# Second attention layer: clearing of the maxima rows moved from the sync DMA queue to the gpsimd DMA queue

A Trainium2 kernel in raw Bass, reviewed for correctness before it was run.

## The reference

~~~python
import numpy as np
import jax
import jax.numpy as jnp
def _softmax(x, axis=-1):
    return jax.nn.softmax(x, axis=axis)
def _gelu(x):
    return jax.nn.gelu(x, approximate=True)
def _silu(x):
    return jax.nn.silu(x)
def _sigmoid(x):
    return jax.nn.sigmoid(x)
def _layernorm(x, axis=-1, eps=1e-05):
    m = jnp.mean(x, axis=axis, keepdims=True)
    v = jnp.var(x, axis=axis, keepdims=True)
    return (x - m) / jnp.sqrt(v + eps)
def _scatter_add(tgt, idx, src, axis=0):
    return tgt.at[idx].add(src)
def _segment_sum(src, seg, n):
    return jax.ops.segment_sum(src, seg, n)
kernel_name = 'mk_decoder_postln_d1_seqx_r8_bb0b5a'
def setup_inputs(seed: int=0):
    np.random.seed(seed)
    _w = jnp.asarray
    def _rec_inputs():
        import jax
        import jax.numpy as jnp
        _rk = jax.random.key(seed)
        x = 7.22e-05 + 1 * jax.random.normal(jax.random.fold_in(_rk, 1), (16, 128, 128), jnp.float32)
        _lenS = 128 - jax.random.randint(jax.random.fold_in(_rk, 7), (16,), 0, max(1, 128 // 4) + 1, jnp.int32)
        _lenS2 = 128 - jax.random.randint(jax.random.fold_in(_rk, 8), (16,), 0, max(1, 128 // 4) + 1, jnp.int32)
        _ctx_1024P = jax.random.normal(jax.random.fold_in(_rk, 11), (16, 16, 128), jnp.float32)
        _ctx_1024c = jax.random.dirichlet(jax.random.fold_in(_rk, 511), 0.3 * jnp.ones((16,), jnp.float32), (16, 128))
        _ctx_1024t = jnp.einsum('bsk,bkd->bsd', _ctx_1024c, _ctx_1024P)
        _ctx_1024t = _ctx_1024t * jax.lax.rsqrt(jnp.mean(jnp.square(_ctx_1024t)) + 1e-12) * 0.953939
        ctx_1024 = 4.13588e-05 + 0.999923 * (_ctx_1024t + 0.3 * jax.random.normal(jax.random.fold_in(_rk, 611), (16, 128, 128), jnp.float32))
        return (x, ctx_1024)
    x, ctx_1024 = _rec_inputs()
    def _L0_attn_setup():
        import jax, jax.numpy as jnp
        import numpy as np
        import math
        B, S, D, H = (1, 256, 128, 16)
        HD = D // H
        SCALE = 1.0 / math.sqrt(HD)
        ENT = 0.5
        DECAY = 0.1
        SUP = 0.3
        EPS = 1e-05
        def _heads(x):
            b, s, _ = x.shape
            return x.reshape(b, s, H, HD).transpose(0, 2, 1, 3)
        key = jax.random.key(seed)
        ks = jax.random.split(key, 24)
        def w(k, shape, s=0.02):
            return jax.random.normal(k, shape, dtype=jnp.float32) * s
        return {'hidden_states': jax.random.normal(ks[0], (B, S, D), dtype=jnp.float32), 'Wq': w(ks[1], (D, D)), 'bq': jnp.zeros((D,), jnp.float32), 'Wk': w(ks[2], (D, D)), 'bk': jnp.zeros((D,), jnp.float32), 'Wv': w(ks[3], (D, D)), 'bv': jnp.zeros((D,), jnp.float32), 'Wo': w(ks[4], (D, D)), 'bo': jnp.zeros((D,), jnp.float32), 'Weq': w(ks[5], (D, D), 0.002), 'beq': jnp.zeros((D,), jnp.float32), 'Wek': w(ks[6], (D, D), 0.002), 'bek': jnp.zeros((D,), jnp.float32), 'amp_w': w(ks[7], (H, D)), 'amp_b': jnp.zeros((H,), jnp.float32), 'ph_w': w(ks[8], (H, D)), 'ph_b': jnp.zeros((H,), jnp.float32), 'mix_w': w(ks[9], (H, HD, HD)), 'mix_b': jnp.zeros((H, HD), jnp.float32), 'ln_g': jnp.ones((D,), jnp.float32), 'ln_b': jnp.zeros((D,), jnp.float32)}
    _L0_attn_all = _L0_attn_setup()
    _L0_attn_in = {k: v for k, v in _L0_attn_all.items() if k in ('Wq', 'bq', 'Wk', 'bk', 'Wv', 'bv', 'Wo', 'bo', 'Weq', 'beq', 'Wek', 'bek', 'amp_w', 'amp_b', 'ph_w', 'ph_b', 'mix_w', 'mix_b', 'ln_g', 'ln_b')}
    del _L0_attn_all
    def _L0_xattn_setup():
        import jax, jax.numpy as jnp
        import numpy as np
        B, L, D, H = (4, 256, 128, 16)
        HD = D // H
        key = jax.random.key(seed)
        ks = jax.random.split(key, 11)
        s = 1.0 / np.sqrt(D)
        return {'query': jax.random.normal(ks[0], (B, L, D), jnp.float32), 'key': jax.random.normal(ks[1], (B, L, D), jnp.float32), 'value': jax.random.normal(ks[2], (B, L, D), jnp.float32), 'Wq': jax.random.normal(ks[3], (D, D), jnp.float32) * s, 'bq': jnp.zeros((D,), jnp.float32), 'Wk': jax.random.normal(ks[4], (D, D), jnp.float32) * s, 'bk': jnp.zeros((D,), jnp.float32), 'Wv': jax.random.normal(ks[5], (D, D), jnp.float32) * s, 'bv': jnp.zeros((D,), jnp.float32), 'Wo': jax.random.normal(ks[6], (D, D), jnp.float32) * s, 'bo': jnp.zeros((D,), jnp.float32)}
    _L0_xattn_all = _L0_xattn_setup()
    _L0_xattn_in = {k: v for k, v in _L0_xattn_all.items() if k in ('Wq', 'bq', 'Wk', 'bk', 'Wv', 'bv', 'Wo', 'bo')}
    del _L0_xattn_all
    def _L0_ffn_setup():
        import jax, jax.numpy as jnp
        import numpy as np
        N_EXPERTS = 16
        TOP_K = 4
        HIDDEN = 128
        INTER = 64
        B, S = (2, 128)
        key = jax.random.key(seed)
        k1, k2, k3, k4, k5 = jax.random.split(key, 5)
        return {'hidden_states': jax.random.normal(k1, (B, S, HIDDEN), dtype=jnp.float32), 'gate_w': jax.random.normal(k2, (N_EXPERTS, HIDDEN), dtype=jnp.float32) * 0.02, 'w1': jax.random.normal(k3, (N_EXPERTS, HIDDEN, INTER), dtype=jnp.float32) * 0.02, 'w3': jax.random.normal(k4, (N_EXPERTS, HIDDEN, INTER), dtype=jnp.float32) * 0.02, 'w2': jax.random.normal(k5, (N_EXPERTS, INTER, HIDDEN), dtype=jnp.float32) * 0.02}
    _L0_ffn_all = _L0_ffn_setup()
    _L0_ffn_in = {k: v for k, v in _L0_ffn_all.items() if k in ('gate_w', 'w1', 'w3', 'w2')}
    del _L0_ffn_all
    return {'x': x, 'ctx_1024': ctx_1024, 'L0_attn_Wq': _L0_attn_in['Wq'], 'L0_attn_bq': _L0_attn_in['bq'], 'L0_attn_Wk': _L0_attn_in['Wk'], 'L0_attn_bk': _L0_attn_in['bk'], 'L0_attn_Wv': _L0_attn_in['Wv'], 'L0_attn_bv': _L0_attn_in['bv'], 'L0_attn_Wo': _L0_attn_in['Wo'], 'L0_attn_bo': _L0_attn_in['bo'], 'L0_attn_Weq': _L0_attn_in['Weq'], 'L0_attn_beq': _L0_attn_in['beq'], 'L0_attn_Wek': _L0_attn_in['Wek'], 'L0_attn_bek': _L0_attn_in['bek'], 'L0_attn_amp_w': _L0_attn_in['amp_w'], 'L0_attn_amp_b': _L0_attn_in['amp_b'], 'L0_attn_ph_w': _L0_attn_in['ph_w'], 'L0_attn_ph_b': _L0_attn_in['ph_b'], 'L0_attn_mix_w': _L0_attn_in['mix_w'], 'L0_attn_mix_b': _L0_attn_in['mix_b'], 'L0_attn_ln_g': _L0_attn_in['ln_g'], 'L0_attn_ln_b': _L0_attn_in['ln_b'], 'L0_xattn_Wq': _L0_xattn_in['Wq'], 'L0_xattn_bq': _L0_xattn_in['bq'], 'L0_xattn_Wk': _L0_xattn_in['Wk'], 'L0_xattn_bk': _L0_xattn_in['bk'], 'L0_xattn_Wv': _L0_xattn_in['Wv'], 'L0_xattn_bv': _L0_xattn_in['bv'], 'L0_xattn_Wo': _L0_xattn_in['Wo'], 'L0_xattn_bo': _L0_xattn_in['bo'], 'L0_ffn_gate_w': _L0_ffn_in['gate_w'], 'L0_ffn_w1': _L0_ffn_in['w1'], 'L0_ffn_w3': _L0_ffn_in['w3'], 'L0_ffn_w2': _L0_ffn_in['w2']}
def reference(x, ctx_1024, L0_attn_Wq, L0_attn_bq, L0_attn_Wk, L0_attn_bk, L0_attn_Wv, L0_attn_bv, L0_attn_Wo, L0_attn_bo, L0_attn_Weq, L0_attn_beq, L0_attn_Wek, L0_attn_bek, L0_attn_amp_w, L0_attn_amp_b, L0_attn_ph_w, L0_attn_ph_b, L0_attn_mix_w, L0_attn_mix_b, L0_attn_ln_g, L0_attn_ln_b, L0_xattn_Wq, L0_xattn_bq, L0_xattn_Wk, L0_xattn_bk, L0_xattn_Wv, L0_xattn_bv, L0_xattn_Wo, L0_xattn_bo, L0_ffn_gate_w, L0_ffn_w1, L0_ffn_w3, L0_ffn_w2):
    import jax
    import jax.numpy as jnp
    def _L0_attn_ref(hidden_states, Wq, bq, Wk, bk, Wv, bv, Wo, bo, Weq, beq, Wek, bek, amp_w, amp_b, ph_w, ph_b, mix_w, mix_b, ln_g, ln_b):
        import jax, jax.numpy as jnp
        import numpy as np
        import math
        B, S, D, H = (1, 256, 128, 16)
        HD = D // H
        SCALE = 1.0 / math.sqrt(HD)
        ENT = 0.5
        DECAY = 0.1
        SUP = 0.3
        EPS = 1e-05
        def _heads(x):
            b, s, _ = x.shape
            return x.reshape(b, s, H, HD).transpose(0, 2, 1, 3)
        hs = hidden_states
        b, s, _ = hs.shape
        q = _heads(hs @ Wq.T + bq)
        k = _heads(hs @ Wk.T + bk)
        v = _heads(hs @ Wv.T + bv)
        scores = jnp.einsum('bhqd,bhkd->bhqk', q, k) * SCALE
        eq = _heads(hs @ Weq.T + beq)
        ek = _heads(hs @ Wek.T + bek)
        pos = jnp.arange(s)
        decay = jnp.exp(-DECAY * jnp.abs(pos[:, None] - pos[None, :]).astype(jnp.float32))
        esc = jnp.einsum('bhqd,bhkd->bhqk', eq, ek) * (1.0 / math.sqrt(HD)) * decay
        attn = jax.nn.softmax(scores + ENT * esc, axis=-1)
        amps = jax.nn.sigmoid(hs @ amp_w.T + amp_b)
        phases = jnp.tanh(hs @ ph_w.T + ph_b) * math.pi
        a = amps.transpose(0, 2, 1)[..., None]
        p = phases.transpose(0, 2, 1)[..., None]
        sup = jnp.einsum('bhsd,hod->bhso', v, mix_w) + mix_b[None, :, None, :]
        mixed = v + SUP * a * jnp.cos(p) * sup + SUP * a * jnp.sin(p) * jnp.roll(sup, 1, axis=-1)
        ctx = jnp.einsum('bhqk,bhkd->bhqd', attn, mixed)
        ctx = ctx.transpose(0, 2, 1, 3).reshape(b, s, D)
        out = ctx @ Wo.T + bo
        res = hs + out
        mu = jnp.mean(res, axis=-1, keepdims=True)
        var = jnp.mean((res - mu) ** 2, axis=-1, keepdims=True)
        return (res - mu) * jax.lax.rsqrt(var + EPS) * ln_g + ln_b
    def _L0_xattn_ref(query, key, value, Wq, bq, Wk, bk, Wv, bv, Wo, bo):
        import jax, jax.numpy as jnp
        import numpy as np
        B, L, D, H = (4, 256, 128, 16)
        HD = D // H
        b = query.shape[0]
        Q = query @ Wq.T + bq
        K = key @ Wk.T + bk
        V = value @ Wv.T + bv
        Q = Q.reshape(b, -1, H, HD).transpose(0, 2, 1, 3)
        K = K.reshape(b, -1, H, HD).transpose(0, 2, 1, 3)
        V = V.reshape(b, -1, H, HD).transpose(0, 2, 1, 3)
        energy = jnp.einsum('bhqd,bhkd->bhqk', Q, K) / jnp.sqrt(jnp.float32(HD))
        attn = jax.nn.softmax(energy, axis=-1)
        x = jnp.einsum('bhqk,bhkd->bhqd', attn, V)
        x = x.transpose(0, 2, 1, 3).reshape(b, -1, D)
        return x @ Wo.T + bo
    def _L0_ffn_ref(hidden_states, gate_w, w1, w3, w2):
        import jax, jax.numpy as jnp
        import numpy as np
        N_EXPERTS = 16
        TOP_K = 4
        HIDDEN = 128
        INTER = 64
        B, S = (2, 128)
        b, s, h = hidden_states.shape
        x = hidden_states.reshape(-1, h)
        logits = jnp.einsum('th,eh->te', x, gate_w)
        probs = jax.nn.softmax(logits, axis=-1)
        topk_w, topk_idx = jax.lax.top_k(probs, TOP_K)
        topk_w = topk_w / jnp.sum(topk_w, axis=-1, keepdims=True)
        one_hot = (topk_idx[..., None] == jnp.arange(N_EXPERTS)).astype(topk_w.dtype)
        scores = jnp.einsum('tk,tke->te', topk_w, one_hot)
        g = jnp.einsum('th,ehi->tei', x, w1)
        u = jnp.einsum('th,ehi->tei', x, w3)
        act = jax.nn.silu(g) * u
        expert_out = jnp.einsum('tei,eih->teh', act, w2)
        out = jnp.einsum('teh,te->th', expert_out, scores)
        return out.reshape(b, s, h)
    x = _layernorm(x + _L0_attn_ref(x, L0_attn_Wq, L0_attn_bq, L0_attn_Wk, L0_attn_bk, L0_attn_Wv, L0_attn_bv, L0_attn_Wo, L0_attn_bo, L0_attn_Weq, L0_attn_beq, L0_attn_Wek, L0_attn_bek, L0_attn_amp_w, L0_attn_amp_b, L0_attn_ph_w, L0_attn_ph_b, L0_attn_mix_w, L0_attn_mix_b, L0_attn_ln_g, L0_attn_ln_b), axis=-1)
    x = _layernorm(x + _L0_xattn_ref(x, ctx_1024, ctx_1024, L0_xattn_Wq, L0_xattn_bq, L0_xattn_Wk, L0_xattn_bk, L0_xattn_Wv, L0_xattn_bv, L0_xattn_Wo, L0_xattn_bo), axis=-1)
    x = _layernorm(x + _L0_ffn_ref(x, L0_ffn_gate_w, L0_ffn_w1, L0_ffn_w3, L0_ffn_w2), axis=-1)
    return x
_drawn_inputs = setup_inputs
def setup_inputs(seed=0):
    import zlib
    import numpy as np
    out = dict(_drawn_inputs(seed))
    spreads = {'L0_attn_bq': (0.0, 0.8),
     'L0_attn_bk': (0.0, 0.8),
     'L0_attn_bv': (0.0, 0.8),
     'L0_attn_bo': (0.0, 0.1),
     'L0_attn_beq': (0.0, 0.8),
     'L0_attn_bek': (0.0, 0.8),
     'L0_attn_amp_b': (0.0, 0.8),
     'L0_attn_ph_b': (0.0, 0.8),
     'L0_attn_mix_b': (0.0, 0.8),
     'L0_attn_ln_g': (1.0, 0.2),
     'L0_attn_ln_b': (0.0, 0.1),
     'L0_xattn_bq': (0.0, 0.378),
     'L0_xattn_bk': (0.0, 0.8),
     'L0_xattn_bv': (0.0, 0.1),
     'L0_xattn_bo': (0.0, 0.1)}
    factors = {'L0_attn_Wq': 8.0,
     'L0_attn_Wk': 8.0,
     'L0_attn_Wv': 8.0,
     'L0_attn_Wo': 5.644,
     'L0_attn_Weq': 8.0,
     'L0_attn_Wek': 8.0,
     'L0_attn_amp_w': 8.0,
     'L0_attn_ph_w': 8.0,
     'L0_attn_mix_w': 8.0,
     'L0_ffn_gate_w': 8.0,
     'L0_ffn_w1': 8.0,
     'L0_ffn_w3': 8.0,
     'L0_ffn_w2': 8.0}
    for name, (base, spread) in spreads.items():
        noise = np.random.default_rng([zlib.crc32(name.encode()), seed]).standard_normal(out[name].shape)
        drawn = base * np.exp(spread * noise) if base else spread * noise
        out[name] = jnp.asarray(drawn.astype(out[name].dtype))
    for name, factor in factors.items():
        out[name] = (out[name] * factor).astype(out[name].dtype)
    return out
~~~

## The kernel before

This version passed the check below.

Parts that the change does not touch are left out, as marked.

~~~python
import math
from contextlib import ExitStack
import concourse.bass as bass
from concourse import mybir
F32 = mybir.dt.float32
BF16 = mybir.dt.bfloat16
U8 = mybir.dt.uint8
ACT = mybir.ActivationFunctionType
ALU = mybir.AluOpType
AX = mybir.AxisListType
NB = 16
S = 128
D = 128
H = 16
HD = D // H
NE = 16
INTER = 64
TOPK = 4
EPS = 1e-5
SCALE = 1.0 / math.sqrt(HD)
ENT = 0.5
DECAY = 0.1
SUP = 0.3
GH = 4
NG = H // GH
NM = NG // 2
Q_PART = (0, 1, 2, 0, 1, 0)
K_PART = (2, 1, 0, 1, 0, 0)
NP = len(Q_PART)
R = NP * HD
MAX_ROWS = slice(64, 64 + H)
KC = NE * INTER // 128
TC = 512
NCH = NB * S // TC
WQ, WEQ, WK, WEK, WV, WO, XQ, XK, XV, XO = range(10)
VSZ = 2 * D + 2 * H
# ... lines 37 to 46 left out
class Batch2(Batch):
    def __init__(self, quad, k):
        super().__init__(quad * 2 + k // 2, k % 2)
        self.quad, self.buf = quad, k
    def back(self, lag):
        k = self.buf - lag
        return Batch2(self.quad + k // 4, k % 4)
def slot_batch(n):
# ... lines 55 to 60 left out
def build(nc, a, k, out):
    with ExitStack() as ctx:
        def sb(name, shape, dt=F32):
            return ctx.enter_context(nc.sbuf_tensor(name, shape, dt))
        def sem(name):
            return ctx.enter_context(nc.semaphore(name))
# ... lines 67 to 113 left out
        stk = [sb(f"stk{p}", [128, 2, H, 2, S], BF16) for p in range(2)]
        stk2 = [stk[k % 2][:].rearrange("p a h u t -> p a (h u t)")[:, :, k // 2 * H * S:k // 2 * H * S + H * S]
                .rearrange("p a (h t) -> p a h t", t=S) for k in range(4)]
        scr1 = nc.dram_tensor("parts1_dram", (NB, 2, NP, 128, 2, S), BF16, kind="Internal").ap()
        scr2 = nc.dram_tensor("parts2_dram", (NB, 2, NP, 128, S), BF16, kind="Internal").ap()
        by_part = [parts[p][:].rearrange("p a c u t -> p (a c) u t") for p in range(2)]
        HIGH, MIDDLE, LOWEST = slice(0, 6, 5), slice(1, 5, 3), slice(2, 4)
# ... lines 121 to 151 left out
        shares_dram = nc.dram_tensor("shares_dram", (2, NE, NB // 2 * S), F32, kind="Internal").ap()
# ... lines 153 to 165 left out
        bank = [ctx.enter_context(nc.psum_tensor(f"bank{i}", [128, 512], F32)) for i in range(8)]
# ... lines 167 to 178 left out
        pe_set = sem("pe_set")
        dve_set = sem("dve_set")
        act_set = sem("act_set")
        gate_step = sem("gate_step")
        pool_set = sem("pool_set")
        stored = sem("stored")
        class Layer:
            def __init__(self, n, kinds):
                self.kinds = kinds
                self.stack_step = 16 * 2
                self.spill_step = 16 * 5
                self.proj_done = sem(f"proj_done{n}")
                self.proj_ev = sem(f"proj_ev{n}")
                self.ent_ev = sem(f"ent_ev{n}")
                self.high = sem(f"high{n}")
                self.rest = sem(f"rest{n}")
                self.mid = sem(f"mid{n}")
                self.low = sem(f"low{n}")
                self.spilled = [sem(f"spilled{n}{p}") for p in range(2)]
                self.stacked = [sem(f"stacked{n}{p}") for p in range(4 * n)]
                self.ent_scores = sem(f"ent_scores{n}")
                self.scores = sem(f"scores{n}")
                self.picked = sem(f"picked{n}")
                self.maxed = sem(f"maxed{n}")
                self.top_t = sem(f"top_t{n}")
                self.top_t_ev = sem(f"top_t_ev{n}")
                self.shifted = sem(f"shifted{n}")
                self.exped = sem(f"exped{n}")
                self.turned = sem(f"turned{n}")
                self.turned_ev = sem(f"turned_ev{n}")
                self.v_ready = sem(f"v_ready{n}")
                self.v_step = sem(f"v_step{n}")
                self.pv = sem(f"pv{n}")
                self.pv_ev = sem(f"pv_ev{n}")
                self.o_tok = sem(f"o_tok{n}")
                self.normed = sem(f"normed{n}")
                self.norm_step = sem(f"norm_step{n}")
                self.o_t = sem(f"o_t{n}")
                self.o_t_ev = sem(f"o_t_ev{n}")
                self.o_out = sem(f"o_out{n}")
                self.tail = sem(f"tail{n}")
                self.var_eps = sem(f"var_eps{n}")
                self.rstd = sem(f"rstd{n}")
        L1, L2 = Layer(1, slice(0, 2)), Layer(2, slice(0, 1))
        zeroed = [sem("zeroed0"), sem("zeroed1")]
        ones_in = sem("ones_in")
        cleared = sem("cleared")
        max_row = [sem("max_row0"), sem("max_row1")]
        TAIL1, TAIL2 = 3, 5
        root = [sem("root0"), sem("root1")]
        root_step = [sem("root_step0"), sem("root_step1")]
        centre = sem("centre")
        gain = sem("gain")
        summed = sem("summed")
        sum_stats = sem("sum_stats")
        sum_mv = sem("sum_mv")
        turn1 = sem("turn1")
        turn1_ev = sem("turn1_ev")
        x1_out = sem("x1_out")
        v2_mm = sem("v2_mm")
        v2_ready = sem("v2_ready")
        xb2 = sem("xb2")
        turn2 = sem("turn2")
        turn2_ev = sem("turn2_ev")
        shares_out = sem("shares_out")
        shared = [sem(f"shared{kk}") for kk in range(KC)]
        route_mm = sem("route_mm")
        route = sem("route")
        route_exp = sem("route_exp")
        route_t = sem("route_t")
        route_ev = sem("route_ev")
        gate_mm = sem("gate_mm")
        up_mm = sem("up_mm")
        silu = sem("silu")
        glu = sem("glu")
        weighted = sem("weighted")
        down = sem("down")
        ftail = sem("ftail")
        fst = sem("fst")
        inner_g = sem("inner_g")
        frs = sem("frs")
        FT = 10
        PE_QK, PE_BIAS, PE_W, PE_MIX, PE_SUP, PE_VSZ, PE_C = 1, 2, 5, 6, 10, 10, 26
        PE_V2 = PE_C + 4
        PE_X = (3, 7, 8, 9)
        DV_BIAS, DV_QK, DV_COLS, DV_MIX, DV_SUP, DV_WALL = 2, 6, 11, 12, 24, 28
        DV_END = DV_WALL + NB
        X_BANK, C_BANK = (4, 5, 7, 4), (5, 7, 4, 5)
        RT_STEPS = 22
        UP_BANK = (2, 3, 6)
        E_BANK = (2, 5)
        S2_BANK = (0, 5)
        block = ctx.enter_context(nc.Block())
        @block.sync
        def _(sp):
            sp.dma_start(ident[:], k["ident"]).then_inc(in_const, 16)
            def load_x(c, done):
                sp.dma_start(x_tok[:, 4 * c:4 * c + 4, :],
                             a["x"][4 * c:4 * c + 4].rearrange("b t d -> t b d")).then_inc(done, 16)
            names = ["L0_attn_Wq", "L0_attn_Weq", "L0_attn_Wk", "L0_attn_Wek", "L0_attn_Wv",
                     "L0_attn_Wo", "L0_xattn_Wq", "L0_xattn_Wk", "L0_xattn_Wv", "L0_xattn_Wo"]
            for i, n in enumerate(names):
                sp.dma_start(wn[:, i, :], a[n]).then_inc(in_qk if i < 4 else in_w, 16)
                if i == 3:
                    load_x(0, in_x0)
            for c in range(1, 4):
                load_x(c, in_x)
            for c in range(4):
                sp.dma_start(c_tok[:, 4 * c:4 * c + 4, :],
                             a["ctx_1024"][4 * c:4 * c + 4].rearrange("b t d -> t b d")).then_inc(in_c, 16)
            def load_ffn():
                sp.dma_start(w1[:].rearrange("p (e i) -> p e i", e=NE),
                             a["L0_ffn_w1"].rearrange("e h i -> h e i")).then_inc(in_ffn, 16)
                sp.dma_start(w3[:].rearrange("p (e i) -> p e i", e=NE),
                             a["L0_ffn_w3"].rearrange("e h i -> h e i")).then_inc(in_ffn, 16)
                sp.dma_start(w2[:], a["L0_ffn_w2"].rearrange("(c e) i h -> (e i) c h", e=2)).then_inc(in_ffn, 16)
            def spill(L, b):
                sp.wait_ge(L.low, b.n + 1)
                if L is L1:
                    src = by_part[b.par].rearrange("p k u t -> p k (u t)")
                    dst = scr1[bass.ds(b.n, 1)].rearrange("b a s p u t -> p (b a) s (u t)")
                else:
                    src = by_part[b.par][:, :, 0, :]
                    dst = scr2[bass.ds(b.n, 1)].rearrange("b a s p t -> p (b a) s t")
                for side in range(2):
                    sp.dma_start(dst[:, side, 0:3], src[:, 3 * side:3 * side + 3]).then_inc(L.spilled[b.par], 16)
                    sp.dma_start(dst[:, side, 3:5], src[:, 4 * side:4 * side + 2]).then_inc(L.spilled[b.par], 16)
                sp.dma_start(dst[:, :, 5], src[:, HIGH]).then_inc(L.spilled[b.par], 16)
            def stack1(b, half):
                if half == 0:
                    sp.wait_ge(L1.spilled[b.par], b.pair * L1.spill_step + L1.spill_step)
                if not isinstance(b.n, int) or b.n >= 2:
                    sp.wait_ge(L1.scores, NG * b.n - NG - NM + NM * half)
                src = scr1[bass.ds(b.n, 1)].rearrange("b a s (f h) u t -> a (b s f) h (u t)", h=H)
                dst = stk[b.par][:].rearrange("p a h u t -> p a h (u t)")
                at = H // 2 * half
                for side in range(2):
                    sp.dma_start(dst[0:R, side, at:at + H // 2], src[side, :, at:at + H // 2]
                                 ).then_inc(L1.stacked[2 * b.par + half], 16)
            def stack2(b, half):
                if half == 0:
                    sp.wait_ge(L2.spilled[b.par], b.pair * L2.spill_step + L2.spill_step)
                if not isinstance(b.n, int) or b.n >= 4:
                    sp.wait_ge(L2.shifted, NG * b.n - 4 * NG + NM + NM * half)
                else:
                    sp.wait_ge(L1.scores, NG * NB - (NG if b.n == 0 else 0))
                src = scr2[bass.ds(b.n, 1)].rearrange("b a s (f h) t -> (b s f) a h t", h=H)
                at = H // 2 * half
                sp.dma_start(stk2[b.buf][0:R, :, at:at + H // 2], src[:, :, at:at + H // 2]
                             ).then_inc(L2.stacked[2 * b.buf + half], 16)
            def clear_maxima(b):
                sp.wait_ge(L2.shifted, NG * b.n - 3 * NG)
                sp.dma_start(stk2[b.buf][MAX_ROWS, 0].rearrange("p h t -> p (h t)").bitcast(F32), k["zeros"]
                             ).then_inc(cleared, 16)
            def pair1(p):
                for par in range(2):
                    b = Batch(p, par)
                    if b.back(-1).live:
                        spill(L1, b.back(-1))
                    if isinstance(p, int) and p == 0:
                        sp.wait_ge(zeroed[par], 1)
                    stack1(b, 0)
                    stack1(b, 1)
            for par in range(2):
                sp.wait_ge(zeroed[par], 1)
                sp.dma_start(stk[par][MAX_ROWS, 1].rearrange("p h u t -> p (h u t)").bitcast(F32)
                             .rearrange("p (k n) -> p k n", k=2),
                             k["own_row"].unsqueeze(1).broadcast_to([H, 2, H * S // 2])).then_inc(ones_in, 16)
            spill(L1, Batch(0, 0))
            pair1(0)
            load_ffn()
            with sp.Fori(1, NB // 2 - 1) as p:
                pair1(p)
            pair1(NB // 2 - 1)
            def quad2(q):
                for i4 in range(4):
                    b = Batch2(q, i4)
                    stack2(b, 0)
                    stack2(b, 1)
                    if not isinstance(b.n, int) or b.n >= 4:
                        clear_maxima(b)
                    if b.back(-1).live:
                        spill(L2, b.back(-1))
            spill(L2, Batch2(0, 0))
            quad2(0)
            with sp.Fori(1, 3) as q:
                quad2(q)
            quad2(3)
            def spill_shares(half):
                sp.wait_ge(route_ev, half + 1)
                sp.dma_start(shares_dram[half].rearrange("e (b t) -> (e b) t", t=S), shares_t[:, half, :]
                             ).then_inc(shares_out, 16)
                sp.wait_ge(shares_out, half * 16 + 16)
            def load_share(c, kk):
                if c >= 1:
                    sp.wait_ge(weighted, (c - 1) * KC + kk + 1)
                at = TC * (c % 2)
                for e in range(2):
                    sp.dma_start(share[kk][INTER * e:INTER * e + INTER, :],
                                 shares_dram[c // 2, 2 * kk + e, at:at + TC].unsqueeze(0).broadcast_to([INTER, TC])
                                 ).then_inc(shared[kk], 16)
            def store(c):
                sp.wait_ge(ftail, c * FT + FT)
                sp.dma_start(out[c * 4:c * 4 + 4].rearrange("b t d -> t b d"), fout[:]).then_inc(stored, 16)
            spill_shares(0)
            sp.wait_ge(L2.shifted, NG * NB)
            for c in range(NCH):
                for kk in range(KC):
                    load_share(c, kk)
                if c == 1:
                    spill_shares(1)
                if c >= 1:
                    store(c - 1)
            store(NCH - 1)
            sp.wait_ge(stored, 16 * NCH)
        @block.gpsimd
        def _(pool):
            def rows(dst, src):
                n = src.shape[0]
                pool.dma_start(dst, src.unsqueeze(0).broadcast_to([128, n])).then_inc(in_rows, 16)
            for r, n in enumerate(("L0_attn_bq", "L0_attn_beq", "L0_attn_bk", "L0_attn_bek", "L0_xattn_bq",
                                   "L0_xattn_bk", "L0_attn_bv")):
                pool.dma_start(bias_rows[r:r + 1, :], a[n].unsqueeze(0)).then_inc(in_bias, 16)
            rows(row_in[:, 0:D], a["L0_attn_bv"])
            rows(row_in[:, D:2 * D], a["L0_attn_mix_b"].rearrange("h o -> (h o)"))
            rows(row_in[:, 2 * D:2 * D + H], a["L0_attn_amp_b"])
            rows(row_in[:, 2 * D + H:VSZ], a["L0_attn_ph_b"])
            rows(bo1[:], a["L0_attn_bo"])
            rows(ln_g[:], a["L0_attn_ln_g"])
            rows(ln_b[:], a["L0_attn_ln_b"])
            rows(bv2[:], a["L0_xattn_bv"])
            rows(bo2[:], a["L0_xattn_bo"])
            pool.memset(stk[1][:].rearrange("p a h u t -> p (a h u t)").bitcast(F32), 0.0).then_inc(zeroed[1], 1)
            pool.memset(minus_half[:], -0.5)
            pool.memset(eps_col[:], EPS)
            pool.memset(zero_col[:], 0.0)
            for p in range(2):
                pool.memset(vmix[p][:, :, 0:3:2, HD:2 * HD], 1.0)
                pool.memset(vmix[p][:, :, 1, :], 0.0)
            def remainder(L, b):
                pool.wait_ge(L.high, b.n + 1)
                if not isinstance(b.n, int) or b.n >= 1:
                    pool.wait_ge(L.low, b.n)
                pool.tensor_tensor(rest[:, :, L.kinds, :], pf[:, :, L.kinds, :], by_part[b.par][:, HIGH, L.kinds, :],
                                   ALU.subtract).then_inc(L.rest, 1)
            def lowest(L, b):
                pool.wait_ge(L.mid, b.n + 1)
                with nc.allow_low_precision(reason="the third of three parts"):
                    pool.tensor_tensor(by_part[b.par][:, LOWEST, L.kinds, :], rest[:, :, L.kinds, :],
                                       by_part[b.par][:, MIDDLE, L.kinds, :], ALU.subtract).then_inc(L.low, 1)
            def mix_values(b):
                if isinstance(b.n, int) and b.n == 0:
                    pool.wait_ge(gate_step, 12)
                if not isinstance(b.n, int) or b.n >= 2:
                    pool.wait_ge(L1.pv, NM * b.n - NM)
                row = vsz[:, bass.ds(b.n, 1), :].rearrange("p b n -> p (b n)")
                val = row[:, 0:D]
                sup = row[:, D:2 * D].rearrange("p (h f) -> p h f", f=HD)
                c1 = coef[:, 0, bass.ds(b.n, 1), :].rearrange("p b h -> p (b h)").unsqueeze(2)
                c2 = coef[:, 1, bass.ds(b.n, 1), :].rearrange("p b h -> p (b h)").unsqueeze(2)
                ma = mixa[:].rearrange("p (h f) -> p h f", f=HD)
                mb = mixb[:].rearrange("p (h f) -> p h f", f=HD)
                pool.tensor_tensor(ma, sup, c1.broadcast_to([128, H, HD]), ALU.mult).then_inc(L1.v_step, 1)
                pool.tensor_tensor(mb[:, :, 1:HD], sup[:, :, 0:HD - 1], c2.broadcast_to([128, H, HD - 1]),
                                   ALU.mult).then_inc(L1.v_step, 1)
                pool.tensor_tensor(mb[:, :, 0:1], sup[:, :, HD - 1:HD], c2, ALU.mult).then_inc(L1.v_step, 1)
                pool.wait_ge(L1.v_step, b.n * 4 + 3)
                pool.tensor_tensor(mixc[:], mixa[:], mixb[:], ALU.add).then_inc(L1.v_step, 1)
                pool.wait_ge(L1.v_step, b.n * 4 + 4)
                pool.tensor_tensor(vmix[b.par][:, :, 0:3:2, 0:HD],
                                   mixc[:].rearrange("p (a e f) -> p a e f", e=2, f=HD),
                                   val.rearrange("p (a e f) -> p a e f", e=2, f=HD), ALU.add).then_inc(L1.v_ready, 1)
            def inverse_root(b, which):
                if which == 0:
                    pool.wait_ge(L1.tail, b.n * TAIL1 + 3)
                else:
                    pool.wait_ge(sum_mv, b.n + 1)
                if not isinstance(b.n, int) or b.n >= 1:
                    pool.wait_ge(centre if which == 0 else x1_out, b.n)
                c = slice(which, which + 1)
                pool.tensor_tensor(veps[:, c], mv[:, which, 1:2], eps_col[:, 0:1], ALU.add
                                   ).then_inc(root_step[which], 1)
                pool.tensor_tensor(neg_mean[:, c], zero_col[:, 0:1], mv[:, which, 0:1], ALU.subtract
                                   ).then_inc(root_step[which], 1)
                pool.wait_ge(root_step[which], b.n * 3 + 2)
                pool.tensor_tensor(rstd[:, c], veps[:, c], minus_half[:, 0:1], ALU.pow).then_inc(root_step[which], 1)
                pool.wait_ge(root_step[which], b.n * 3 + 3)
                pool.tensor_tensor(neg_bias[:, c], neg_mean[:, c], rstd[:, c], ALU.mult).then_inc(root[which], 1)
            def gain_and_sum(b):
                pool.wait_ge(centre, b.n + 1)
                pool.tensor_tensor(gained[:], centred[:], ln_g[:], ALU.mult).then_inc(gain, 1)
                pool.wait_ge(gain, b.n + 1)
                if not isinstance(b.n, int) or b.n >= 2:
                    pool.wait_ge(x1_out, b.n - 1)
                pool.tensor_tensor(res2[b.par][:], gained[:], xl_all[:, bass.ds(b.n, 1), :].rearrange("p b n -> p (b n)"),
                                   ALU.add).then_inc(summed, 1)
            def power(L, b, which, step, per, steps):
                pool.wait_ge(L.tail, b.n * steps + step)
                pool.tensor_tensor(rstd[:, which:which + 1], veps[:, which:which + 1], minus_half[:, 0:1],
                                   ALU.pow).then_inc(L.rstd, 1)
            def slot1(p, par):
                b = Batch(p, par)
                if b.back(5).live:
                    gain_and_sum(b.back(5))
                if b.back(-2).live:
                    remainder(L1, b.back(-2))
                if b.back(4).live:
                    inverse_root(b.back(4), 0)
                if b.back(1).live:
                    mix_values(b.back(1))
                if b.back(-2).live:
                    lowest(L1, b.back(-2))
                if b.back(5).live:
                    inverse_root(b.back(5), 1)
            def pair1(p):
                for par in range(2):
                    slot1(p, par)
            for par in range(2):
                remainder(L1, Batch(0, par))
                lowest(L1, Batch(0, par))
            slot1(0, 0)
            pool.wait_ge(in_rows, 9 * 16)
            pool.wait_ge(in_x0, 16)
            pool.wait_ge(in_x, 3 * 16)
            pool.tensor_tensor(xb_all[:], x_tok[:], bo1[:].unsqueeze(1).broadcast_to([128, NB, D]),
                               ALU.add).then_inc(pool_set, 1)
            pool.tensor_tensor(xl_all[:], x_tok[:], ln_b[:].unsqueeze(1).broadcast_to([128, NB, D]),
                               ALU.add).then_inc(pool_set, 1)
            slot1(0, 1)
            pair1(1)
            pair1(2)
            pair1(3)
            with pool.Fori(4, 6) as p:
                pair1(p)
            pair1(6)
            def residual_bias(lo, hi):
                pool.wait_ge(x1_out, hi)
                pool.tensor_tensor(xb_all[:, lo:hi, :], x1[:, lo:hi, :],
                                   bo2[:].unsqueeze(1).broadcast_to([128, hi - lo, D]), ALU.add).then_inc(xb2, 1)
            def values2(b):
                if isinstance(b.n, int) and b.n < 2:
                    pool.wait_ge(L1.pv, NM * NB)
                    pool.wait_ge(v2_ready, 4)
                else:
                    pool.wait_ge(L2.pv, NM * b.n - NM)
                pool.tensor_copy(vmix[b.par][:, :, 0:3:2, 0:HD],
                                 v2_all[:, bass.ds(b.n, 1), :].rearrange("p b (a e f) -> p (b a) e f", e=2, f=HD)
                                 ).then_inc(L2.v_ready, 1)
            def slot2(b):
                if b.back(5).live:
                    power(L2, b.back(5), 0, 4, 1, TAIL2)
                if b.back(-3).live:
                    remainder(L2, b.back(-3))
                if b.back(1).live:
                    values2(b.back(1))
                if b.back(-3).live:
                    lowest(L2, b.back(-3))
            def first_parts2(k):
                remainder(L2, Batch2(0, k))
                lowest(L2, Batch2(0, k))
            slot1(7, 0)
            pool.wait_ge(L1.low, NB)
            first_parts2(0)
            slot1(7, 1)
            residual_bias(0, 8)
            first_parts2(1)
            slot1(8, 0)
            first_parts2(2)
            slot1(8, 1)
            slot2(slot_batch(0))
            slot1(9, 0)
            slot2(slot_batch(1))
            residual_bias(8, 12)
            slot1(9, 1)
            slot2(slot_batch(2))
            slot1(10, 0)
            slot2(slot_batch(3))
            residual_bias(12, NB)
            slot2(slot_batch(4))
            with pool.Fori(1, 3) as q:
                for i4 in range(1, 5):
                    slot2(Batch2(q, 0).back(-i4))
            for n in range(13, NB + 4):
                slot2(slot_batch(n))
            def weight(c, kk):
                u = c * KC + kk
                pool.wait_ge(shared[kk], c * 32 + 32)
                pool.wait_ge(silu, u + 1)
                if not isinstance(u, int) or u >= 2:
                    pool.wait_ge(glu, u - 1)
                pool.tensor_tensor(h1[kk % 2], sg[kk % 2], share[kk], ALU.mult).then_inc(weighted, 1)
            def final_root(c):
                pool.wait_ge(ftail, c * FT + 6)
                pool.tensor_tensor(frstd[:], fveps[:], minus_half[:, 0:4], ALU.pow).then_inc(frs, 1)
            def chunk(c):
                for kk in range(KC):
                    weight(c, kk)
                    if isinstance(c, int) and (c, kk) == (0, 0):
                        slot2(slot_batch(NB + 4))
                    if kk == 3 and (not isinstance(c, int) or c >= 1):
                        final_root(c - 1)
            chunk(0)
            with pool.Fori(1, NCH) as c:
                chunk(c)
            final_root(NCH - 1)
        @block.tensor
        def _(pe):
            def project1(b, side):
                if side == 0 and (not isinstance(b.n, int) or b.n >= 1):
                    pe.wait_ge(L1.proj_ev, b.n * 2)
                    pe.wait_ge(L1.ent_ev, b.n * 2)
                xt = x_t[:, bass.ds(b.n * S, S)]
                for ent in range(2):
                    m = pe.matmul(bank[6][:, 256 * side + 128 * ent:256 * side + 128 * ent + 128],
                                  wqk1[:, side, ent, :, :].rearrange("p f h -> p (f h)"), xt, start=True, stop=True)
                if side == 1:
                    m.then_inc(L1.proj_done, 1)
            def project2(b):
                if not isinstance(b.n, int) or b.n >= 1:
                    pe.wait_ge(L2.proj_ev, b.n * 2)
                    if not isinstance(b.n, int) or b.n >= 5:
                        pe.wait_ge(L2.top_t_ev, b.n - 4)
                pe.matmul(bank[6][:, 0:128], xw_t[:, 0, :], x_t[:, bass.ds(b.n * S, S)], start=True, stop=True)
                pe.matmul(bank[6][:, 128:256], xw_t[:, 1, :], c_t[:, bass.ds(b.n * S, S)],
                          start=True, stop=True).then_inc(L2.proj_done, 1)
            def entangled_score(b, g):
                u = b.n * NG + g
                if isinstance(u, int) and u == 0:
                    pe.wait_ge(ones_in, 32)
                if g in (0, 2):
                    pe.wait_ge(L1.stacked[2 * b.par + g // 2], b.pair * L1.stack_step + L1.stack_step)
                if not isinstance(u, int) or u >= 2:
                    pe.wait_ge(L1.picked, u - 1)
                for j in range(GH):
                    m = pe.matmul(bank[E_BANK[g % 2]][:, 128 * j:128 * j + 128], stk[b.par][:, 0, head(g, j), 1, :],
                                  stk[b.par][:, 1, head(g, j), 1, :], start=True, stop=True)
                m.then_inc(L1.ent_scores, 1)
            def score(b, g):
                u = b.n * NG + g
                if not isinstance(u, int) or u >= 2:
                    pe.wait_ge(L1.exped, u - 1)
                for j in range(GH):
                    m = pe.matmul(bank[g % 2][:, 128 * j:128 * j + 128], stk[b.par][:, 0, head(g, j), 0, :],
                                  stk[b.par][:, 1, head(g, j), 0, :], start=(j == 0), stop=True,
                                  skip_group_check=True)
                m.then_inc(L1.scores, 1)
            def subtract_max(b, g):
                u = b.n * NG + g
                pe.wait_ge(L1.maxed, u + 1)
                pe.matmul(bank[g % 2][:].rearrange("p (h t) -> p h t", h=GH), neg_ident[:],
                          shift[:, g % 2, :].unsqueeze(2).broadcast_to([128, GH, S]),
                          start=False, stop=True, skip_group_check=True).then_inc(L1.shifted, 1)
            def turn(b, g):
                u = b.n * NG + g
                pe.wait_ge(L1.exped, u + 1)
                if not isinstance(u, int) or u >= 1:
                    pe.wait_ge(L1.turned_ev, u)
                for j in range(GH):
                    t = pe.transpose(bank[3][:, 128 * j:128 * j + 128], prob[g % 2][:, j, :], ident[:])
                t.then_inc(L1.turned, 1)
            def score2(b, g):
                u = b.n * NG + g
                if g in (0, 2):
                    pe.wait_ge(L2.stacked[2 * b.buf + g // 2], b.quad * 16 + 16)
                if g == 0 and (not isinstance(b.n, int) or b.n >= 4):
                    pe.wait_ge(cleared, b.n * 16 - 48)
                if not isinstance(u, int) or u >= 2:
                    pe.wait_ge(L2.maxed, u - 1)
                for j in range(GH):
                    m = pe.matmul(bank[S2_BANK[g % 2]][:, 128 * j:128 * j + 128], stk2[b.buf][:, 0, head(g, j), :],
                                  stk2[b.buf][:, 1, head(g, j), :], start=True, stop=True)
                m.then_inc(L2.scores, 1)
            def turn_top(b):
                pe.wait_ge(L2.maxed, b.n * NG + NG)
                if not isinstance(b.n, int) or b.n + 4 <= NB:
                    pe.wait_ge(L2.proj_ev, b.n * 2 + 8)
                else:
                    pe.wait_ge(L2.proj_ev, NB * 2)
                if not isinstance(b.n, int) or b.n >= 1:
                    pe.wait_ge(L2.top_t_ev, b.n)
                pe.transpose(bank[6][0:H, 256:256 + S // 2].bitcast(BF16), top[:, b.par, :], ident_bf[:]
                             ).then_inc(L2.top_t, 1)
            def score_t(b, g):
                u = b.n * NG + g
                if not isinstance(u, int) or u >= 2:
                    pe.wait_ge(L2.exped, u - 1)
                if g == 0:
                    pe.wait_ge(max_row[b.par], b.pair * 16 + 16)
                for j in range(GH):
                    m = pe.matmul(bank[2 + g % 2][:, 128 * j:128 * j + 128], stk2[b.buf][:, 1, head(g, j), :],
                                  stk2[b.buf][:, 0, head(g, j), :], start=True, stop=True)
                m.then_inc(L2.shifted, 1)
            def weigh(L, b, m):
                done = L.turned_ev if L is L1 else L.exped
                pe.wait_ge(done, b.n * NG + 2 * m + 2)
                if m == 0:
                    pe.wait_ge(L.v_ready, b.n + 1)
                    if not isinstance(b.n, int) or b.n >= 1:
                        pe.wait_ge(L.pv_ev, b.n)
                    elif L is L2:
# ... lines 679 to 955 left out
        def _(act):
# ... lines 957 to 987 left out
            def exponent(L, b, g):
                u = b.n * NG + g
                act.wait_ge(L.shifted, u + 1)
                if not isinstance(u, int) or u >= 2:
                    act.wait_ge(L.turned, u - 1)
                act.activation(prob[g % 2][:].rearrange("p h t -> p (h t)"), bank[g % 2][:], ACT.Exp
                               ).then_inc(L.exped, 1)
            def exponent2(b, g):
                u = b.n * NG + g
                act.wait_ge(L2.shifted, u + 1)
                if not isinstance(u, int) or u >= 4:
                    act.wait_ge(L2.pv, b.n * NM + g // 2 - 1)
# ... lines 1000 to 1003 left out
            def take_top(b):
# ... lines 1005 to 1009 left out
                act.wait_ge(L2.top_t_ev, b.n + 1)
                act.dma_start(stk2[b.buf][MAX_ROWS, 0], top_t[:, b.par, :].unsqueeze(1).broadcast_to([H, H, S])
                              ).then_inc(max_row[b.par], 16)
            def take_turned(L, b, g):
# ... lines 1014 to 1193 left out
        def _(dve):
# ... lines 1195 to 1277 left out
            def maximum(b, g):
# ... lines 1279 to 1281 left out
                if not isinstance(u, int) or u >= 2:
                    dve.wait_ge(L1.shifted, u - 1)
                carry(3)
                with nc.allow_low_precision(reason="the shift cancels"):
# ... lines 1286 to 1491 left out
            ROUTE_AT = [(0, 5), (0, 6), (0, 7), (1, 0), (1, 1), (1, 2), (1, 3)]
# ... lines 1493 to 1540 left out
_OUTS = [((NB, S, D), "float32")]
def kernel(**inputs):
# ... lines 1543 to 1548 left out
    consts = {
# ... lines 1550 to 1552 left out
        "own_row": _np.repeat(_np.eye(H), S // 2, axis=1) * 1.0019378662109375,
        "zeros": _np.zeros((H, H * S // 2)),
    }
    nc = _bacc.Bacc("TRN2", target_bir_lowering=False, num_devices=1)
    arrays, args, kargs = {}, {}, {}
    for name in inputs:
        v = _np.ascontiguousarray(inputs[name])
        arrays[f"in_{name}_dram"] = v
        args[name] = nc.dram_tensor(f"in_{name}_dram", v.shape, _mybir.dt.from_np(v.dtype), kind="ExternalInput").ap()
    for name, v in consts.items():
        v = _np.ascontiguousarray(v.astype(_np.float32))
        arrays[f"const_{name}_dram"] = v
        kargs[name] = nc.dram_tensor(f"const_{name}_dram", v.shape, _mybir.dt.from_np(v.dtype), kind="ExternalInput").ap()
    outs = []
    for i, (shape, dtype) in enumerate(_OUTS):
        outs.append(nc.dram_tensor(f"out_{i}_dram", shape, _mybir.dt.from_np(_np.dtype(dtype)), kind="ExternalOutput").ap())
# ... lines 1569 to 1572 left out
~~~

## The change

In the second layer, each of the four stack buffers carries 16 rows that hold the shifted maxima. Those rows must be zero again before a later batch's first score matmuls read the buffer. The change issues that zeroing DMA from the gpsimd queue, at the head of `slot2`, one slot before the batch needs it, instead of from the sync queue between `stack2` and `spill`. The sync engine is then left with only the spill and stack traffic of the layer, while the waits on `L2.shifted` and `cleared` keep their meaning.

~~~diff
--- before.py
+++ after.py
@@ -325,12 +325,8 @@
                 src = scr2[bass.ds(b.n, 1)].rearrange("b a s (f h) t -> (b s f) a h t", h=H)
                 at = H // 2 * half
                 sp.dma_start(stk2[b.buf][0:R, :, at:at + H // 2], src[:, :, at:at + H // 2]
                              ).then_inc(L2.stacked[2 * b.buf + half], 16)
-            def clear_maxima(b):
-                sp.wait_ge(L2.shifted, NG * b.n - 3 * NG)
-                sp.dma_start(stk2[b.buf][MAX_ROWS, 0].rearrange("p h t -> p (h t)").bitcast(F32), k["zeros"]
-                             ).then_inc(cleared, 16)
             def pair1(p):
                 for par in range(2):
                     b = Batch(p, par)
                     if b.back(-1).live:
@@ -354,10 +350,8 @@
                 for i4 in range(4):
                     b = Batch2(q, i4)
                     stack2(b, 0)
                     stack2(b, 1)
-                    if not isinstance(b.n, int) or b.n >= 4:
-                        clear_maxima(b)
                     if b.back(-1).live:
                         spill(L2, b.back(-1))
             spill(L2, Batch2(0, 0))
             quad2(0)
@@ -523,9 +517,15 @@
                     pool.wait_ge(L2.pv, NM * b.n - NM)
                 pool.tensor_copy(vmix[b.par][:, :, 0:3:2, 0:HD],
                                  v2_all[:, bass.ds(b.n, 1), :].rearrange("p b (a e f) -> p (b a) e f", e=2, f=HD)
                                  ).then_inc(L2.v_ready, 1)
+            def clear_maxima(b):
+                pool.wait_ge(L2.shifted, NG * b.n - 3 * NG)
+                pool.dma_start(stk2[b.buf][MAX_ROWS, 0].rearrange("p h t -> p (h t)").bitcast(F32), k["zeros"]
+                               ).then_inc(cleared, 16)
             def slot2(b):
+                if b.back(-1).live and (not isinstance(b.n, int) or b.n >= 3):
+                    clear_maxima(b.back(-1))
                 if b.back(5).live:
                     power(L2, b.back(5), 0, 4, 1, TAIL2)
                 if b.back(-3).live:
                     remainder(L2, b.back(-3))
~~~

## The check

The check is the build for the chip, then a run in the instruction-level simulator with its race detector on. The run must end, and the outputs must be finite and agree with the reference within bounds. The ways it can end:

A. it passes
B. a data race: two accesses to the same memory (SBUF, PSUM or DRAM) that nothing orders, a PSUM bank conflict among them
C. a semaphore race: a wait that different increments can meet, or an increment or clear that is not ordered with a wait and can change what the wait sees
D. deadlock or hang: instructions wait on each other for ever, whether the build finds the cycle, the simulator stops, or the run times out
E. NaN or inf turns up in an output or on the way
F. wrong values: finite, but they differ from the reference by more than the check allows
G. a read of memory that was never written or still holds another tile's data, or an access out of bounds
H. the build refuses the kernel: no space, an operand or instruction that the hardware rules do not allow, or a check of the builder such as low-precision accumulation
I. the chip stops the program with an error

## The review, before the run

**Clears issued against clears awaited.** `slot2(b)` clears `b.back(-1)`, which is batch n+1, when n >= 3 and that batch is live.
- `slot_batch(3)` and `slot_batch(4)` clear batches 4 and 5.
- The loop runs `Batch2(q, 0).back(-i4)` for i4 = 1..4 and q = 1, 2. These are slots 5..12, and they clear 6..13.
- The static tail clears 14 and 15. Slot 15 would clear batch 16, which the `live` test should exclude, just as it must already stop `back(-3)` at slot 13.

That makes 12 clears in ascending order, or 192 increments. `score2` waits `cleared >= b.n * 16 - 48`, which is 16 for batch 4 and 192 for batch 15. These match.

**Buffer index.** At i4 = 4 the slot is `Batch2(q+1, 0)`, and its `back(-1)` is `Batch2(q+1, 1)`, buffer 1. `slot_batch(3).back(-1)` is `Batch2(1, 0)`, buffer 0. Both agree with the `stk2[b.buf]` that `score2` reads.

**Reuse of the rows.** `pool.wait_ge(L2.shifted, NG * b.n - 3 * NG)` means every `score_t` group of batch b-4 is done. PE runs `score2(b-4)` earlier, so all reads of that buffer are finished. The ACT write of the maxima for b-4 is covered too, because `score_t` waits `max_row` at g == 0. The next ACT write, for b, follows `top_t_ev`, `turn_top`, `maxed` and `score2(b)`, and `score2(b)` has waited on `cleared`. The rows are 64..79 of side 0, while `stack2` writes rows 0..47, so the two DMAs never overlap.

**Ordering lost on sync.** `stack2(b, 1)` waits `NG*b.n - 4*NG + NM + NM`, which is 4(b-3). That equals the removed wait, so `spill` keeps the same bound.

**Deadlock on the in-order gpsimd stream.** Slot n now blocks on `score_t(n-3)` before `power(n-5)`, `remainder(n+3)`, `values2(n-1)` and `lowest(n+3)`.
- `values2(n-1)` already waited `L2.pv >= 2(n-2)`, which implies the same `score_t`. Only `power` and the remainder are newly held back.
- `score_t(n-3)` needs exponents of its own batch. Those need `weigh(n-4)`, whose values come from slot n-3.
- The projections ahead of it are limited by `pf` reuse. At slot 3, PE can reach `project2(7)` on `remainder(5)` from slot 2. `score_t(0)` sitting behind `project2(8)` would close a cycle.
- The PE slot order is not shown. The bank 6 waits in `turn_top` and `project2` suggest `score_t` runs about one slot after `score2`, which leaves one or two slots of margin.
- At the layer seam, `slot1(10, 0)`, the last first-layer slot, precedes `slot2(3)`. `residual_bias(12, NB)` feeds late tails.

**One semaphore for successive clears.** This place deserves the least trust. Nothing makes clear b complete before clear b+1 is issued, since that one waits only for `score_t(b-3)`. The Trainium skill, "DMA: Bandwidth & Descriptors", warns that two in-flight DMAs sharing a semaphore can fill each other's count. The sync version had the same structure: one `cleared` semaphore, one queue, and the same `shifted` bounds. On sync a later `spilled` wait fell between the clears, but it proves an earlier DMA complete only if the queue is taken as FIFO. In that model the gpsimd queue's increments are ordered as well. In practice the clears are about a slot apart and small (16 rows of 4 KiB).

**Build rules.** Source and destination are both fp32 through the bitcast, so there is no cast. Addresses are static. Symbolic waits already occur in the gpsimd loop. Shapes match: `zeros` is 16 × 1024 fp32 against 16 × 2048 bf16.

**Numerics and initialisation.** Unchanged. The first four batches still use the initial zeroing, and later batches get the same zeros.

Chances: A 0.73, B 0.03, C 0.09, D 0.10, E 0.005, F 0.015, G 0.005, H 0.02, I 0.005.

Forecast: A

## The result

The version failed with a semaphore race.

~~~text
SemaphoreRace: PE (I-3185) waits for semaphore $197 cleared >= 16, which can be met by Pool (I-1343) (incremented it to 16) and also by Pool (I-1354) (incremented it to 32): on hardware the wait may pass after either.
~~~

## Why

**What the message names.** `score2` waits `cleared >= b.n * 16 - 48`, which is 16 only for batch 4, so PE's wait is the one ahead of that batch's first score matmuls. Clears leave Pool in ascending batch order. The increment to 16 is therefore the clear of batch 4, issued in `slot2(slot_batch(3))`. The increment to 32 is the clear of batch 5, issued in `slot2(slot_batch(4))`.

**The fault.** Both DMAs end in `.then_inc(cleared, 16)` on one semaphore, and nothing makes the first complete before the second is issued. The waits that Pool passes from the first clear up to the second are:
- in `remainder`, on `L.high` and `L.low`;
- in `values2`, on `L2.pv >= 2`;
- in `lowest`, on `L.mid`;
- in `residual_bias(12, NB)`, on `x1_out`;
- in the second clear itself, on `L2.shifted >= 8`.

None of these is a wait on a DMA's own semaphore, and none names `cleared`. ACT's DMA of batch 1's maxima stands behind the last one, but nothing shown orders it after the first clear. The last one proves that `score_t` of batch 1 is done. By the message, that does not place PE's wait for batch 4 ahead of the second clear. Both clears can then be in flight while PE waits for 16.

A count of 16 is the sum of sixteen separate +1 writes, one per DMA engine. With two DMAs in flight, eight engines that have finished both also make 16, while the other eight have finished neither. So the increment to 16 does not have to be the completion of batch 4's clear.

**Why the sync version was different.** There, quad 1 ran `stack2(4)`, `clear_maxima(4)`, `spill(5)`, then `stack2(5, 0)`, and only later `clear_maxima(5)`. `stack2(5, 0)` waits for the full count of `spill(5)`: pair 2, `2 * 80 + 80 = 240`, which is three spills of 80 on that parity.

The Trainium skill, "DMA: Bandwidth & Descriptors", states that a DMA engine's semaphore write lands only after all of that engine's earlier writes. The spill spans 128 partitions and the clear 16 rows, so by the page's rule both use all 16 engines. The spill's full count therefore implies that batch 4's clear had counted to 16 before batch 5's was issued. The `spilled` wait thus ordered the clears as a side effect. The move to Pool left it behind.

**Repair (none is shown; not run).** The smallest one puts a wait for the previous clear in front of the DMA in `clear_maxima`:

~~~python
if not isinstance(b.n, int) or b.n >= 5:
    pool.wait_ge(cleared, b.n * 16 - 64)
~~~

Batch 5 then waits for 16, batch 6 for 32, and so on to batch 15 for 176. Each increment of 16 is complete before the next clear is issued, so a value of 32 implies the earlier 16. This would be a cure and not a silencer. It adds no cycle, because an issued clear depends on nothing further.

Four semaphores indexed by `b.buf`, awaited at `b.quad * 16`, should also work (not run). The next clear on the same semaphore waits for all of `score_t(b)`, which lies behind `score2(b)` through `turn_top` and `max_row`.

The row slice, the bitcast and the live test have nothing to do with the fault. The `shifted` bound is the same as in the sync version; it is right for the reuse of the rows but too early to order successive clears against PE's wait.

**Not settled.** The tool's rule is not printed, so it is not shown that it accepted the sync version by way of the `spilled` wait. PE's slot order is left out. Whether anything else would fail behind this message is unknown.

## On a chip

It could do harm: by the Trainium skill's page "DMA: Bandwidth & Descriptors", two DMAs in flight on one semaphore can fill each other's count, and stale data was seen that way on trn2. Here PE could read maxima rows of batch 0 that are not yet zero and compute wrong scores for batch 4. The clears are small and issued about a slot apart, so the window may be narrow; no chip run is shown.

## The review in hindsight

The review found the right place, called it the one that "deserves the least trust", cited the rule that decides it, and still gave C only 0.09.

The step that went wrong is that the `spilled` wait "proves an earlier DMA complete only if the queue is taken as FIFO", from which the review put the gpsimd queue on the same footing. By the page's rule the proof needs less than a FIFO of whole DMAs: order within each engine, and an issuer that waits for the full count of a later DMA on the same engines before it issues the next clear. Sync did that in `stack2(5, 0)`; Pool has no such wait between two clears. "The sync version had the same structure" was therefore untrue in the one respect that mattered, and the review had itself noted the `spilled` wait in between.

"In practice the clears are about a slot apart and small" argues from timing, which orders nothing.

The section on counts showed that 192 increments match a last wait of 192. That rules out a lost or surplus clear, not a mixed count.

The code gave a further hint. `L2.stacked` is split by buffer and half, so that PE's wait precedes the next increment of the same semaphore, and `max_row` is split by parity. `cleared` had neither a split nor, after the move, a completion wait between two clears.

## What to carry to other kernels

When a DMA moves to another issuing engine, list the waits the old engine passed between two DMAs that count on the same semaphore, and check that the new engine still passes one that proves the first complete. For each partial wait on a DMA semaphore, ask whether the next DMA on it can be issued before the first has its full count. If it can, give each in-flight slot its own semaphore, and ask the same question of the next DMA on each, or make the issuer wait for the full count; matching totals and a single queue do not settle this question.
